# A change to a kernel

A Trainium2 kernel in raw Bass. Each change is traced through the code before it is run; then its result is given, and at the end why.

## The inputs

From the reference program:

~~~python
kernel_name = 'mk_dlrm_tower_d1_rec_r8_75e179'
~~~

The reference program's inputs, by name, type and shape:

~~~text
dense_ctx: float32 [2048, 16]
ids: int32 [2048, 40]
tbl_0: float32 [12500, 32]
tbl_1: float32 [125000, 32]
tbl_2: float32 [1000, 32]
tbl_3: float32 [1000, 32]
tbl_4: float32 [1250, 32]
tbl_5: float32 [1250, 32]
tbl_6: float32 [125000, 32]
tbl_7: float32 [1250, 32]
tbl_8: float32 [1250, 32]
tbl_9: float32 [1250, 32]
tbl_10: float32 [1250, 32]
tbl_11: float32 [12500, 32]
tbl_12: float32 [1000, 32]
tbl_13: float32 [1250, 32]
tbl_14: float32 [125000, 32]
tbl_15: float32 [1250, 32]
tbl_16: float32 [1250, 32]
tbl_17: float32 [1000, 32]
tbl_18: float32 [1250, 32]
tbl_19: float32 [1000, 32]
tbl_20: float32 [12500, 32]
tbl_21: float32 [12500, 32]
tbl_22: float32 [125000, 32]
tbl_23: float32 [12500, 32]
tbl_24: float32 [1000, 32]
tbl_25: float32 [1250, 32]
tbl_26: float32 [1250, 32]
tbl_27: float32 [125000, 32]
tbl_28: float32 [125000, 32]
tbl_29: float32 [12500, 32]
tbl_30: float32 [125000, 32]
tbl_31: float32 [1250, 32]
tbl_32: float32 [1000, 32]
tbl_33: float32 [1000, 32]
tbl_34: float32 [1000, 32]
tbl_35: float32 [1000, 32]
tbl_36: float32 [1000, 32]
tbl_37: float32 [1000, 32]
tbl_38: float32 [1000, 32]
tbl_39: float32 [1000, 32]
W_top1: float32 [32, 512]
b_top1: float32 [512]
W_top2: float32 [512, 256]
b_top2: float32 [256]
W_top3: float32 [256, 1]
L0_rec_W: float32 [780, 32, 32]
L0_rec_dense_w: float32 [780, 16]
L0_rec_dense_b: float32 [16]
L0_rec_gamma: float32 [16]
L0_rec_beta: float32 [16]
~~~

## The kernel

This version passes the check below. Parts that the changes do not touch are left out, as marked.

~~~python
import concourse.bass as bass
import concourse.mybir as mybir
from concourse.alu_op_type import AluOpType as ALU
from contextlib import ExitStack
F32 = mybir.dt.float32
I32 = mybir.dt.int32
BF16 = mybir.dt.bfloat16
FP16 = mybir.dt.float16
ACT = mybir.ActivationFunctionType
AX = mybir.AxisListType
FIELDS, EMB, DENSE, BATCH = 40, 32, 16, 2048
LN_EPS = 1e-3
SLOTS = 4
GROUPS = FIELDS // SLOTS
CB = 512
BT = CB // 128
CHUNKS = BATCH // CB
HID1, HID2 = 512, 256
M1, M2 = HID1 // 128, HID2 // 128
ROW = SLOTS * EMB
PICK_P = 128
PICKED = ((2, 3, 12, 17), (19, 24, 32, 33), (34, 35, 36, 37))
PG = len(PICKED)
GATHERED = (38, 39, 4, 5, 7, 8, 9, 10, 13, 15, 16, 18, 25, 26, 31, 0, 11, 20, 21, 23, 29, 1, 6, 14, 22, 27, 28, 30)
FIELD_AT = [f for g in PICKED for f in g] + list(GATHERED)
PICK_V = [[10 if f in (4, 5) else 8 for f in g] for g in PICKED]
V_AT = [[sum(v[:r]) for r in range(SLOTS)] for v in PICK_V]
V_SUM = [sum(v) for v in PICK_V]
STAGE_AT = [sum(V_SUM[:g]) * EMB for g in range(PG + 1)]
PARTS = 3
PAIRS = []
for _s in range(GROUPS):
# ... lines 33 to 35 left out
NP = len(PAIRS)
NH = 2 * NP
FIRST = [min(n for n, p in enumerate(PAIRS) if s in p[1:]) for s in range(GROUPS)]
DIAG = (((0, 1), (0, 2), (1, 3)), ((3, 0), (2, 1), (2, 3)))
W_START = [SLOTS * EMB * sum(1 if p[0] == "full" else 2 for p in PAIRS[:n]) for n in range(NP + 1)]
W_COLS = W_START[-1]
W_CUTS = [0] + [W_START[FIRST[s]] for s in (2, 4, 6, 8)] + [W_COLS]
T_RING = 3
U_RING = 6
X_RING = 12
X_COLS = 16
HOT_LEAD = 2
HOT_RING = 4
STAGE_SLOT = 3
assert STAGE_AT[-1] <= (X_RING - STAGE_SLOT) * BT * ROW
TURNS = CB // 32
COLS_AT = {FIRST[s] - 3: s for s in range(PG, GROUPS)}
PICK_AT = {11: (0, 0), 12: (0, 1), 13: (0, 2), 14: (0, 3), 26: (1, 0), 27: (1, 1), 29: (1, 2), 30: (1, 3),
           44: (2, 0), 45: (2, 1), 47: (2, 2), 48: (2, 3)}
PIECES = list(PICK_AT.values())
OWN_PICKS = {0: [(2, 0), (2, 1)], 1: [(2, 2), (2, 3)]}
OWN_HOTS = {(0, 0): [(2, 0)], (0, 1): [(2, 1)], (1, 0): [(2, 2)], (1, 1): [(2, 3)]}
DW_EARLY = 4 * 8
def piece_blocks(g, k):
    return [v for v in (2 * k, 2 * k + 1) if v < max(PICK_V[g])]
MLP_KINDS = [("rows", 0), ("turn", 0)] + [("layer1", m) for m in range(M1)] + [("layer2", m) for m in range(M2)] \
    + [("layer3", 0)]
MLP_STEPS = len(MLP_KINDS)
MLP_PLACES = ((2,), (15,), (16,), (17,), (18,), (19,), (20, 21, 22, 23), (36, 37, 38, 39), (41, 42))
MLP_NEEDS = {"turn": 0, "layer1": 1, "layer2": 1 + M1, "layer3": MLP_STEPS - 2}
LN_OPS, ROOT_OP = 10, 5
LN_AT = {3 + n + (1 if n > ROOT_OP else 0): n for n in range(LN_OPS)}
ROOT_AT = 3 + ROOT_OP + 1
def block_no(c, g, v):
    at = [(gg, vv) for gg, k in PIECES for vv in piece_blocks(gg, k)]
    return c * len(at) + at.index((g, v))
BLOCKS = sum(len(piece_blocks(*piece)) for piece in PIECES)
def by_vector(c, v):
    return c == 0 or v % 2 == 0
def hots_made(c, g, v, vector):
    n = block_no(c, g, v) + 1
    first = min(n, BLOCKS)
    rest = [by_vector(1, vv) for gg, k in PIECES for vv in piece_blocks(gg, k)]
    later = sum(rest[i % BLOCKS] == vector for i in range(max(n - BLOCKS, 0)))
    return (first if vector else 0) + later
def side_uses():
    out = [("pick", 0, 0), ("pick", 0, 1)]
    for c in range(CHUNKS):
        for p in range(NP):
            if c == 0 and p in OWN_PICKS:
                out += [("pick", 0, g) for g, k in OWN_PICKS[p] if k == 0]
            if c > 0:
                out += [("mlp", c - 1, n) for n, places in enumerate(MLP_PLACES) if places[0] == p]
            if c + 1 < CHUNKS and p in PICK_AT and PICK_AT[p][1] == 0:
                out.append(("pick", c + 1, PICK_AT[p][0]))
    return out
SIDE = side_uses()
def tower(nc, ids, pick_ids, wide_scratch, pick_tables, iota, base_rows, dense_ctx, table, w_pairs, dense_w, dense_b, gamma, beta, eye, group_sum,
          w1, b1, w2, b2, w3, out):
    ctx = ExitStack()
    with ctx:
        def sb(name, shape, dt=F32):
            return ctx.enter_context(nc.sbuf_tensor(name, shape, dt))
        def sem(name):
            return ctx.enter_context(nc.semaphore(name))
        index = sb("index", [128, GROUPS - PG, CHUNKS, TURNS], I32)
        base = sb("base", [128, GROUPS - PG])
        x_rows = sb("x_rows", [128, X_RING, TURNS, EMB])
        x_cols = sb("x_cols", [128, X_COLS, CB])
        w_sb = sb("w_sb", [128, W_COLS])
        parts = [sb(f"parts{g}", [PICK_P, PARTS, V_SUM[g] * EMB], BF16) for g in range(PG)]
        wide = sb("wide", [PICK_P, 2, SLOTS, CB], FP16)
        hot = sb("hot", [PICK_P, HOT_RING, SLOTS, CB], BF16)
        iota_sb = sb("iota_sb", [PICK_P, 2, 18])
        dw = sb("dw", [128, NH * 2, DENSE])
        u = sb("u", [128, U_RING, 2, CB])
        ident = sb("ident", [128, 128])
# ... lines 113 to 137 left out
        hid2 = sb("hid2", [128, M2, CB])
        y_row = sb("y_row", [1, CB])
        stage = x_rows[0:PICK_P, STAGE_SLOT:, :, :].rearrange("p a b n -> p (a b n)")
        tables_sb = [stage[:, STAGE_AT[g]:STAGE_AT[g + 1]] for g in range(PG)]
        t_ps = ctx.enter_context(nc.psum_tensor("t_ps", [128, T_RING, 2, CB], F32))
        side_ps = ctx.enter_context(nc.psum_tensor("side_ps", [128, CB], F32))
        h_ps = ctx.enter_context(nc.psum_tensor("h_ps", [128, CB], F32))
        def last_ps(n):
            return t_ps[:, n // 2 % T_RING, n % 2, :]
        index_in = [sem(f"index_in{i}") for i in range(2)]
        gathered = [[sem(f"gathered{i}_{s}") for s in range(PG, GROUPS)] for i in range(2)]
        ids_cast, iota_in = sem("ids_cast"), sem("iota_in")
        table_in = [sem(f"table_in{g}") for g in range(PG)]
        wide_in = [sem(f"wide_in{i}") for i in range(2)]
        part_high, part_rest, part_mid, part_low = sem("part_high"), sem("part_rest"), sem("part_mid"), sem("part_low")
        hot_dve, hot_square, hot_act, hot_used = sem("hot_dve"), sem("hot_square"), sem("hot_act"), sem("hot_used")
# ... lines 154 to 166 left out
        def half_no(c, p, half):
            return c * NH + 2 * p + half + 1
        def pair_no(c, p):
            return c * NP + p + 1
        def group_no(c, s):
            return c * PG + s + 1 if s < PG else c * (GROUPS - PG) + s - PG + 1
        def group_ok(s):
            return pick_ok if s < PG else cols_ok
        def mlp_no(c, n):
            return c * MLP_STEPS + n + 1
        def half_of(g, half):
            cut = V_AT[g][2] * EMB
            return slice(half * cut, cut if half == 0 else V_SUM[g] * EMB)
        def x_of(c, s):
            return (c * GROUPS + s) % X_COLS
        def ring_of(c, s):
            return (group_no(c, s) - 1) % X_RING
        @block.gpsimd
        def _(pool):
            pool.dma_start(wide_scratch, pick_ids).then_inc(ids_cast, 16)
            for c in range(CHUNKS):
                for s in range(PG, GROUPS):
                    if (c, s) == (0, PG):
                        pool.wait_ge(index_ok, 1)
                    if (c, s) == (0, PG + 1):
                        pool.wait_ge(index_ok, GROUPS - PG)
                    if (c, s) == (0, PG + STAGE_SLOT):
                        pool.wait_ge(part_low, 2 * PG)
                    if group_no(c, s) > X_RING:
                        pool.wait_ge(cols_ok, group_no(c, s) - X_RING)
                    for n in range(TURNS):
                        pool.indirect_dma_start(
                            x_rows[:, ring_of(c, s), n, :], None, table,
                            bass.IndirectOffsetOnAxis(ap=index[:, s - PG, c, n:n + 1], axis=0),
                        ).then_inc(gathered[c % 2][s - PG], 16)
        @block.sync
        def _(sp):
            def load_wide(c, g):
                n = c * PG + g
                if n >= 2:
                    cc, gg = divmod(n - 2, PG)
                    last = max(PICK_V[gg]) - 1
                    sp.wait_ge(hot_dve, hots_made(cc, gg, last, True))
                    if cc > 0:
                        sp.wait_ge(hot_act, hots_made(cc, gg, last, False))
                sp.dma_start(wide[:, n % 2, :, :].rearrange("p r n -> p (r n)"),
                             wide_scratch[n:n + 1, :].to_broadcast([PICK_P, SLOTS * CB])).then_inc(wide_in[n % 2], 16)
            sp.dma_start(index[:, 0, :, :], ids[:, 0, :, :]).then_inc(index_in[0], 16)
            sp.dma_start(base[:, :], base_rows).then_inc(index_in[0], 16)
            sp.dma_start(index[:, 1:, :, :], ids[:, 1:, :, :]).then_inc(index_in[1], 16)
            def load_table(g):
                sp.dma_start(tables_sb[g], pick_tables[:, STAGE_AT[g]:STAGE_AT[g + 1]]).then_inc(table_in[g], 16)
            def load_w(i):
                sp.dma_start(w_sb[:, W_CUTS[i]:W_CUTS[i + 1]], w_pairs[:, W_CUTS[i]:W_CUTS[i + 1]]).then_inc(w_in[i], 16)
            def load_dw(tiles, landed):
                for k in range(SLOTS):
                    src = dense_w[k:k + 1, tiles]
                    sp.dma_start(dw[k * EMB:(k + 1) * EMB, tiles, :],
                                 src.to_broadcast([EMB, src.shape[1], DENSE])).then_inc(landed, 16)
            load_table(0)
            sp.dma_start(iota_sb[:, :, :], iota).then_inc(iota_in, 16)
            sp.wait_ge(ids_cast, 16)
            load_wide(0, 0)
            load_table(1)
            load_wide(0, 1)
            load_w(0)
            load_dw(slice(0, DW_EARLY), dw_in)
            load_table(2)
            load_wide(0, 2)
            load_w(1)
            sp.dma_start(ident[:, :], eye).then_inc(ident_in, 16)
            load_w(2)
            load_dw(slice(DW_EARLY, None), dw_late_in)
            for i in range(3, len(W_CUTS) - 1):
                load_w(i)
            for dst, src in small:
                sp.dma_start(dst, src).then_inc(small_in, 16)
            for c in range(1, CHUNKS):
                for g in range(PG):
                    load_wide(c, g)
        @block.scalar
        def _(act):
            def cols_out(c, s):
                act.wait_ge(hot_used, block_no(c, s, max(PICK_V[s]) - 1) + 1)
                if c * GROUPS + s >= X_COLS:
                    act.wait_ge(u_ok, half_no((c * GROUPS + s - X_COLS) // GROUPS, NP - 1, 1))
                nc.scalar.activation(x_cols[:, x_of(c, s), :], side_ps[:, :], ACT.Copy).then_inc(pick_ok, 1)
            def split_high(g, half):
                act.wait_ge(table_in[g], 16)
                nc.scalar.activation(parts[g][:, 0, half_of(g, half)], tables_sb[g][:, half_of(g, half)], ACT.Copy)\
                  .then_inc(part_high, 1)
            def split_mid(g, half):
                act.wait_ge(part_rest, 2 * g + half + 1)
                nc.scalar.activation(parts[g][:, 1, half_of(g, half)], tables_sb[g][:, half_of(g, half)], ACT.Copy)\
                  .then_inc(part_mid, 1)
            def hots(c, g, v):
                n = block_no(c, g, v)
                if v <= 1:
                    act.wait_ge(wide_in[(c * PG + g) % 2], 16 * ((c * PG + g) // 2 + 1))
                if n >= HOT_RING:
                    act.wait_ge(hot_used, n - HOT_RING + 1)
                for half in (0, 1):
                    if v >= PICK_V[g][2 * half]:
                        continue
                    column = v + (8 if PICK_V[g][2 * half] == 10 else 0)
                    op = nc.scalar.activation(hot[:, n % HOT_RING, 2 * half:2 * half + 2, :],
                                              wide[:, (c * PG + g) % 2, 2 * half:2 * half + 2, :], ACT.Square,
                                              bias=iota_sb[:, 1, column:column + 1])
                op.then_inc(hot_square, 1)
                act.wait_ge(hot_square, hots_made(c, g, v, False))
                used = slice(0 if v < PICK_V[g][0] else 2, SLOTS)
                nc.scalar.activation(hot[:, n % HOT_RING, used, :], hot[:, n % HOT_RING, used, :], ACT.Relu,
                                     bias=1.0, scale=-1.0).then_inc(hot_act, 1)
            def sums_out(c):
                act.wait_ge(summed, pair_no(c, NP - 1))
                if c >= 1:
                    act.wait_ge(mlp_mm, mlp_no(c - 1, 0))
                nc.scalar.activation(h_sums[:, :], h_ps[:, :], ACT.Copy).then_inc(h_out, 1)
            def load_dense(c):
                if c >= 1:
                    act.wait_ge(mlp_mm, mlp_no(c - 1, 1))
                act.dma_start(z_rows[:, :, DENSE:2 * DENSE], dense_ctx[c].rearrange("(b p) n -> p b n", p=128))\
                   .then_inc(dense_in, 16)
            def norm_root(c):
                act.wait_ge(ln_op, c * LN_OPS + ROOT_OP + 1)
                nc.scalar.activation(ln_root[:, :], ln_ve[:, :], ACT.Sqrt).then_inc(root, 1)
            def mlp_step(c, n, ps):
                kind, m = MLP_KINDS[n]
                act.wait_ge(mlp_mm, mlp_no(c, n))
                if kind == "rows":
                    op = nc.scalar.activation(h_rows[:, :, :], ps[:, 0:BT * DENSE]
                                              .rearrange("p (b d) -> p b d", d=DENSE), ACT.Copy)
                elif kind == "turn":
                    op = nc.scalar.activation(z_cols[:, :], ps[0:2 * DENSE, :], ACT.Copy)
                elif kind == "layer1":
                    op = nc.scalar.activation(hid1[:, m, :], ps, ACT.Relu, bias=b1_sb[:, m:m + 1])
                elif kind == "layer2":
                    op = nc.scalar.activation(hid2[:, m, :], ps, ACT.Relu, bias=b2_sb[:, m:m + 1])
                else:
                    if c >= 1:
                        act.wait_ge(y_out, 16 * c)
                    op = nc.scalar.activation(y_row[:, :], ps[0:1, :], ACT.Copy)
                op.then_inc(mlp_act, 1)
                if kind == "layer3":
                    act.wait_ge(mlp_act, mlp_no(c, n))
                    act.dma_start(out[c:c + 1, :], y_row[:, :]).then_inc(y_out, 16)
            act.wait_ge(iota_in, 16)
            for g in range(PG):
                for half in (0, 1):
# ... lines 316 to 321 left out
            for c in range(CHUNKS):
                for p in range(NP):
                    if c == 0 and p in OWN_PICKS:
                        for g, k in OWN_PICKS[p]:
                            if k == (max(PICK_V[g]) - 1) // 2:
                                cols_out(0, g)
                    if c > 0:
                        if p == 1:
                            act.wait_ge(small_in, 16 * len(small))
                            sums_out(c - 1)
                            load_dense(c - 1)
                        if p == ROOT_AT:
                            norm_root(c - 1)
                        for n, places in enumerate(MLP_PLACES):
                            if p == places[-1]:
                                mlp_step(c - 1, n, side_ps[:, :])
                    if c + 1 < CHUNKS:
                        if p in PICK_AT and PICK_AT[p] == (PICK_AT[p][0], (max(PICK_V[PICK_AT[p][0]]) - 1) // 2):
                            cols_out(c + 1, PICK_AT[p][0])
                        if p + HOT_LEAD in PICK_AT:
                            g, k = PICK_AT[p + HOT_LEAD]
                            for v in piece_blocks(g, k):
                                if not by_vector(c + 1, v):
                                    hots(c + 1, g, v)
            sums_out(CHUNKS - 1)
            load_dense(CHUNKS - 1)
            for n in range(MLP_STEPS):
                mlp_step(CHUNKS - 1, n, last_ps(n))
                if n == 0:
                    norm_root(CHUNKS - 1)
            act.wait_ge(y_out, 16 * CHUNKS)
        @block.vector
        def _(dve):
            def multiply(c, p, half):
                kind, a, b = PAIRS[p]
                n = half_no(c, p, half) - 1
                dve.wait_ge(t_ok, n + 1)
                if p == 0 or max(a, b) > max(PAIRS[p - 1][1:]):
                    dve.wait_ge(group_ok(max(a, b)), group_no(c, max(a, b)))
                if n >= U_RING:
                    dve.wait_ge(summed, (n - U_RING) // 2 + 1)
                g = x_of(c, b if kind == "full" or half else a)
                nc.vector.tensor_tensor(u[:, n % U_RING], t_ps[:, n % T_RING],
                                        x_cols[:, g:g + 1, :].to_broadcast([128, 2, CB]), ALU.mult).then_inc(u_ok, 1)
            def cols(c, s):
                dve.wait_ge(gathered[c % 2][s - PG], 16 * TURNS * (c // 2 + 1))
                nc.vector.transpose(x_cols[:, x_of(c, s), :], x_rows[:, ring_of(c, s), :, :].rearrange("p n e -> p (n e)"))\
                  .then_inc(cols_ok, 1)
            def over_rows(ap):
                return ap.unsqueeze(1).to_broadcast([128, BT, DENSE])
            def over_dense(ap):
                return ap.unsqueeze(2).to_broadcast([128, BT, DENSE])
            def norm_op(c, n):
# ... lines 375 to 397 left out
                else:
                    op = nc.vector.tensor_tensor(z_rows[:, :, 0:DENSE], ln_g[:, :, :], over_rows(beta_b[:, :]), ALU.add)
                op.then_inc(ln_op, 1)
            def split_rest(g, half):
                dve.wait_ge(part_high, 2 * g + half + 1)
                nc.vector.tensor_tensor(tables_sb[g][:, half_of(g, half)], tables_sb[g][:, half_of(g, half)],
                                        parts[g][:, 0, half_of(g, half)], ALU.subtract).then_inc(part_rest, 1)
            def split_low(g, half):
                dve.wait_ge(part_mid, 2 * g + half + 1)
                nc.vector.tensor_tensor(parts[g][:, 2, half_of(g, half)], tables_sb[g][:, half_of(g, half)],
                                        parts[g][:, 1, half_of(g, half)], ALU.subtract).then_inc(part_low, 1)
            def hots(c, g, v):
                n = block_no(c, g, v)
                if v <= 1:
                    dve.wait_ge(wide_in[(c * PG + g) % 2], 16 * ((c * PG + g) // 2 + 1))
                if n >= HOT_RING:
                    dve.wait_ge(hot_used, n - HOT_RING + 1)
                if len(set(PICK_V[g])) == 1:
                    op = nc.vector.tensor_scalar(hot[:, n % HOT_RING, :, :], wide[:, (c * PG + g) % 2, :, :],
                                                 iota_sb[:, 0, v:v + 1], None, ALU.is_equal)
                else:
                    for half in (0, 1):
                        if v >= PICK_V[g][2 * half]:
                            continue
                        column = v + (8 if PICK_V[g][2 * half] == 10 else 0)
                        op = nc.vector.tensor_scalar(hot[:, n % HOT_RING, 2 * half:2 * half + 2, :],
                                                     wide[:, (c * PG + g) % 2, 2 * half:2 * half + 2, :],
                                                     iota_sb[:, 0, column:column + 1], None, ALU.is_equal)
                op.then_inc(hot_dve, 1)
            def field_rows(g):
                dve.wait_ge(index_in[min(g, 1)], 32 if g == 0 else 16)
                nc.vector.tensor_scalar(index[:, g, :, :], index[:, g, :, :], base[:, g:g + 1], None, ALU.add)\
                  .then_inc(index_ok, 1)
            for g in range(GROUPS - PG):
                field_rows(g)
            nc.vector.memset(h_ps[:, :], 0.0).then_inc(memset_ok, 1)
            nc.vector.memset(ones[:, :], 1.0).then_inc(memset_ok, 1)
            nc.vector.memset(ln_ve[:, :], 1.0).then_inc(memset_ok, 1)
            split_rest(0, 0)
            split_rest(0, 1)
            split_low(0, 0)
            split_low(0, 1)
            dve.wait_ge(iota_in, 16)
            for g in (0, 1):
                for v in range(max(PICK_V[g])):
                    hots(0, g, v)
                    if v in (2, 3, 4, 5):
                        (split_rest if v < 4 else split_low)(g + 1, v % 2)
            for c in range(CHUNKS):
                for p in range(NP):
                    for half in (0, 1):
                        multiply(c, p, half)
                        if c == 0:
                            for g, k in OWN_HOTS.get((p, half), []):
                                for v in piece_blocks(g, k):
                                    hots(0, g, v)
                    if p in COLS_AT:
                        cols(c, COLS_AT[p])
                    if c + 1 < CHUNKS and p + HOT_LEAD + 1 in PICK_AT:
                        g, k = PICK_AT[p + HOT_LEAD + 1]
                        for v in piece_blocks(g, k):
                            if by_vector(c + 1, v):
                                hots(c + 1, g, v)
                    if c > 0 and p in LN_AT:
                        if LN_AT[p] == 0:
                            dve.wait_ge(small_in, 16 * len(small))
                        norm_op(c - 1, LN_AT[p])
            for n in range(LN_OPS):
                norm_op(CHUNKS - 1, n)
        @block.tensor
        def _(pe):
            def side_free(use):
                at = SIDE.index(use)
                if at > 0:
                    kind, c, n = SIDE[at - 1]
                    if kind == "pick":
                        pe.wait_ge(pick_ok, group_no(c, n))
                    else:
                        pe.wait_ge(mlp_act, mlp_no(c, n))
            def pick(c, g, v):
                n = block_no(c, g, v)
                if by_vector(c, v):
                    pe.wait_ge(hot_dve, hots_made(c, g, v, True))
                else:
                    pe.wait_ge(hot_act, hots_made(c, g, v, False))
                for part in range(PARTS):
                    for r in range(SLOTS):
                        if v < PICK_V[g][r]:
                            at = (V_AT[g][r] + v) * EMB
                            last = nc.tensor.matmul(side_ps[r * EMB:(r + 1) * EMB, :], parts[g][:, part, at:at + EMB],
                                                    hot[:, n % HOT_RING, r, :], start=v == 0 and part == 0,
                                                    stop=v == PICK_V[g][r] - 1 and part == PARTS - 1)
                last.then_inc(hot_used, 1)
            def pick_piece(c, g, k):
                if k == 0:
                    side_free(("pick", c, g))
                for v in piece_blocks(g, k):
                    pick(c, g, v)
            def products(c, p, half):
                kind, a, b = PAIRS[p]
                n = half_no(c, p, half) - 1
                if n >= T_RING:
                    pe.wait_ge(u_ok, n - T_RING + 1)
                at = W_START[p]
                for i in range(2):
                    if kind == "full":
                        r = 2 * half + i
                        rows = slice(r * EMB, (r + 1) * EMB)
                        last = nc.tensor.matmul(t_ps[:, n % T_RING, i, :], w_sb[rows, at:at + ROW],
                                                x_cols[rows, x_of(c, a), :], start=True, stop=True)
                    else:
                        rows = slice(2 * i * EMB, 2 * (i + 1) * EMB)
                        w = at + half * ROW
                        last = nc.tensor.matmul(t_ps[:, n % T_RING, i, :], w_sb[rows, w:w + ROW],
                                                x_cols[rows, x_of(c, b if half else a), :], start=True, stop=True)
                last.then_inc(t_ok, 1)
            def sums(c, p):
                for half in (0, 1):
                    n = half_no(c, p, half) - 1
                    pe.wait_ge(u_ok, n + 1)
                    for i in range(2):
                        r = 2 * half + i
                        last = nc.tensor.matmul(h_ps[32 * r:32 * r + DENSE, :], dw[:, 4 * p + r, :],
                                                u[:, n % U_RING, i, :], start=p == 0, stop=p == NP - 1)
                last.then_inc(summed, 1)
            def mlp_step(c, n, ps, share=0, shares=1):
                kind, m = MLP_KINDS[n]
                if n >= 1 and share == 0:
                    pe.wait_ge(mlp_act, mlp_no(c, MLP_NEEDS[kind]))
                if kind == "rows":
                    pe.wait_ge(h_out, c + 1)
                    for bt in range(BT):
                        dst = ps[:, bt * DENSE:(bt + 1) * DENSE]
                        nc.tensor.matmul(dst, h_sums[:, bt * 128:(bt + 1) * 128], gsum[:, :], start=True, stop=False)
                        last = nc.tensor.matmul(dst, ones[:, :], db_row[:, :], start=False, stop=True)
                elif kind == "turn":
                    pe.wait_ge(ln_op, (c + 1) * LN_OPS)
                    pe.wait_ge(dense_in, 16 * (c + 1))
                    for bt in range(BT):
                        last = nc.tensor.transpose(ps[0:2 * DENSE, bt * 128:(bt + 1) * 128], z_rows[:, bt, :], ident[:, :])
                elif kind == "layer1":
                    last = nc.tensor.matmul(ps, w1_sb[:, m * 128:(m + 1) * 128], z_cols[:, :], start=True, stop=True)
                elif kind == "layer2":
                    for k in range(share * M1 // shares, (share + 1) * M1 // shares):
                        last = nc.tensor.matmul(ps, w2_sb[:, k, m * 128:(m + 1) * 128], hid1[:, k, :],
                                                start=k == 0, stop=k == M1 - 1)
                else:
                    for k in range(share * M2 // shares, (share + 1) * M2 // shares):
                        last = nc.tensor.matmul(ps[0:1, :], w3_sb[:, k:k + 1], hid2[:, k, :],
                                                start=k == 0, stop=k == M2 - 1)
                if share == shares - 1:
                    last.then_inc(mlp_mm, 1)
            for g in (0, 1):
                pe.wait_ge(part_low, 2 * (g + 1))
                for k in range(-(-max(PICK_V[g]) // 2)):
                    pick_piece(0, g, k)
            pe.wait_ge(memset_ok, 3)
            pe.wait_ge(pick_ok, group_no(0, 1))
            for c in range(CHUNKS):
                for p in range(NP):
                    if p == 0 or max(PAIRS[p][1:]) > max(PAIRS[p - 1][1:]):
                        pe.wait_ge(group_ok(max(PAIRS[p][1:])), group_no(c, max(PAIRS[p][1:])))
                    for i, at in enumerate(W_CUTS[:-1]):
                        if c == 0 and at == W_START[p]:
# ... lines 562 to 564 left out
                    if c > 0:
                        for n, places in enumerate(MLP_PLACES):
                            if p in places:
                                if p == places[0]:
                                    side_free(("mlp", c - 1, n))
                                mlp_step(c - 1, n, side_ps[:, :], places.index(p), len(places))
                    if c == 0 and p in OWN_PICKS:
                        for g, k in OWN_PICKS[p]:
                            if k == 0:
                                pe.wait_ge(part_low, 2 * (g + 1))
                            pick_piece(0, g, k)
                    if c + 1 < CHUNKS and p in PICK_AT:
                        pick_piece(c + 1, *PICK_AT[p])
                    if p > 0:
                        if c == 0 and p == 1:
                            pe.wait_ge(dw_in, 16 * SLOTS)
                        if c == 0 and 4 * (p - 1) == DW_EARLY:
                            pe.wait_ge(dw_late_in, 16 * SLOTS)
                        if c > 0 and p == 1:
                            pe.wait_ge(h_out, c)
                        sums(c, p - 1)
                    elif c > 0:
                        sums(c - 1, NP - 1)
                        if c == 1:
                            pe.wait_ge(small_in, 16 * len(small))
                            pe.wait_ge(ident_in, 16)
            sums(CHUNKS - 1, NP - 1)
            for n in range(MLP_STEPS):
                mlp_step(CHUNKS - 1, n, last_ps(n))
def kernel(**inputs):
# ... lines 595 to 597 left out
    arr = {k: np.asarray(v) for k, v in inputs.items()}
    w_in, dense_in = arr["L0_rec_W"], arr["L0_rec_dense_w"]
    w_pairs = np.zeros((SLOTS, EMB, W_COLS), np.float32)
    dense_w = np.zeros((SLOTS, NH * 2, DENSE), np.float32)
    def place(at, tile, fi, fj, r, s):
        lo, hi = min(fi, fj), max(fi, fj)
        pair = lo * (FIELDS - 1) - lo * (lo - 1) // 2 + hi - lo - 1
        w_pairs[r, :, at + s * EMB:at + (s + 1) * EMB] = w_in[pair] if fi < fj else w_in[pair].T
        dense_w[s, tile] = dense_in[pair]
# ... lines 607 to 617 left out
    all_rows = np.concatenate([arr[f"tbl_{f}"] for f in GATHERED])
    begins = np.cumsum([0] + [len(arr[f"tbl_{f}"]) for f in GATHERED[:-1]]).astype(np.int32)
    base = np.repeat(begins.reshape(GROUPS - PG, SLOTS).T, 32, axis=0).astype(np.float32)
    ids = arr["ids"].reshape(CHUNKS, TURNS, 32, FIELDS)[:, :, :, list(GATHERED)].reshape(CHUNKS, TURNS, 32, GROUPS - PG, SLOTS)
    ids = ids.transpose(4, 2, 3, 0, 1).reshape(128, GROUPS - PG, CHUNKS, TURNS)
    pick_tables = np.zeros((PICK_P, STAGE_AT[-1]), np.float32)
    for g, fields in enumerate(PICKED):
        for r, f in enumerate(fields):
            at, table = STAGE_AT[g] + V_AT[g][r] * EMB, arr[f"tbl_{f}"]
            padded = np.zeros((PICK_P * PICK_V[g][r], EMB), np.float32)
            padded[:len(table)] = table
            pick_tables[:, at:at + PICK_V[g][r] * EMB] = padded.reshape(PICK_P, -1)
    rows = np.concatenate([v * np.arange(PICK_P)[:, None] + np.arange(v)[None, :] for v in (8, 10)], axis=1)
    data = {
        "ids": ids,
        "pick_ids": arr["ids"][:, [f for g in PICKED for f in g]].reshape(CHUNKS, CB, PG, SLOTS).transpose(0, 2, 3, 1)
        .reshape(CHUNKS * PG, SLOTS * CB),
        "pick_tables": pick_tables,
        "iota": np.stack([rows, -rows], axis=1).astype(np.float32),
# ... lines 637 to 645 left out
        "group_sum": np.tile(np.eye(32, DENSE, dtype=np.float32), (SLOTS, 1)),
# ... lines 647 to 654 left out
    for name, a in data.items():
        arrays[f"in_{name}"] = np.ascontiguousarray(a)
        aps[name] = nc.dram_tensor(f"in_{name}", a.shape, mybir.dt.from_np(a.dtype), kind="ExternalInput").ap()
    out = nc.dram_tensor("out", (CHUNKS, CB), F32, kind="ExternalOutput").ap()
    wide_scratch = nc.dram_tensor("wide_scratch", (CHUNKS * PG, SLOTS * CB), FP16).ap()
# ... lines 660 to 665 left out
~~~

## The check

Each version is built for the chip and then run in the instruction-level simulator with its race detector on. The run must end, and the outputs must be finite and agree with the reference within bounds. A version can fail by a data race, a semaphore race, a deadlock, NaN or inf, wrong values, a read of memory that it has not written, or a refusal by the build. The simulator fills memory that was never written with NaN and refuses most reads of bytes that still belong to an earlier tile.

## Change 1, to the kernel above

~~~diff
--- before.py
+++ after.py
@@ -23,10 +23,8 @@
 PG = len(PICKED)
 GATHERED = (38, 39, 4, 5, 7, 8, 9, 10, 13, 15, 16, 18, 25, 26, 31, 0, 11, 20, 21, 23, 29, 1, 6, 14, 22, 27, 28, 30)
 FIELD_AT = [f for g in PICKED for f in g] + list(GATHERED)
-PICK_V = [[10 if f in (4, 5) else 8 for f in g] for g in PICKED]
-V_AT = [[sum(v[:r]) for r in range(SLOTS)] for v in PICK_V]
-V_SUM = [sum(v) for v in PICK_V]
-STAGE_AT = [sum(V_SUM[:g]) * EMB for g in range(PG + 1)]
+PICK_V = 8
+PART = SLOTS * PICK_V * EMB
 PARTS = 3
 PAIRS = []
 for _s in range(GROUPS):
@@ -47,35 +45,31 @@
 HOT_LEAD = 2
 HOT_RING = 4
 STAGE_SLOT = 3
-assert STAGE_AT[-1] <= (X_RING - STAGE_SLOT) * BT * ROW
+assert PG * PART <= (X_RING - STAGE_SLOT) * BT * ROW
 TURNS = CB // 32
 COLS_AT = {FIRST[s] - 3: s for s in range(PG, GROUPS)}
-PICK_AT = {11: (0, 0), 12: (0, 1), 13: (0, 2), 14: (0, 3), 26: (1, 0), 27: (1, 1), 29: (1, 2), 30: (1, 3),
-           44: (2, 0), 45: (2, 1), 47: (2, 2), 48: (2, 3)}
+PICK_AT = {p: (g, v) for g, at in enumerate((5, 29, 39)) for v, p in enumerate([*range(at, at + 4), *range(at + 5, at + 9)])}
 PIECES = list(PICK_AT.values())
-OWN_PICKS = {0: [(2, 0), (2, 1)], 1: [(2, 2), (2, 3)]}
-OWN_HOTS = {(0, 0): [(2, 0)], (0, 1): [(2, 1)], (1, 0): [(2, 2)], (1, 1): [(2, 3)]}
+OWN_PICKS = {0: [(2, 0), (2, 1), (2, 2), (2, 3)], 1: [(2, 4), (2, 5), (2, 6), (2, 7)]}
+OWN_HOTS = {(0, 0): [(2, 0), (2, 1)], (0, 1): [(2, 2), (2, 3)], (1, 0): [(2, 4), (2, 5)], (1, 1): [(2, 6), (2, 7)]}
 DW_EARLY = 4 * 8
-def piece_blocks(g, k):
-    return [v for v in (2 * k, 2 * k + 1) if v < max(PICK_V[g])]
 MLP_KINDS = [("rows", 0), ("turn", 0)] + [("layer1", m) for m in range(M1)] + [("layer2", m) for m in range(M2)] \
     + [("layer3", 0)]
 MLP_STEPS = len(MLP_KINDS)
-MLP_PLACES = ((2,), (15,), (16,), (17,), (18,), (19,), (20, 21, 22, 23), (36, 37, 38, 39), (41, 42))
+MLP_PLACES = ((2,), (15,), (16,), (17,), (18,), (19,), (20, 21, 22, 23), (24, 25, 26, 27), (28,))
 MLP_NEEDS = {"turn": 0, "layer1": 1, "layer2": 1 + M1, "layer3": MLP_STEPS - 2}
 LN_OPS, ROOT_OP = 10, 5
 LN_AT = {3 + n + (1 if n > ROOT_OP else 0): n for n in range(LN_OPS)}
 ROOT_AT = 3 + ROOT_OP + 1
 def block_no(c, g, v):
-    at = [(gg, vv) for gg, k in PIECES for vv in piece_blocks(gg, k)]
-    return c * len(at) + at.index((g, v))
-BLOCKS = sum(len(piece_blocks(*piece)) for piece in PIECES)
+    return c * BLOCKS + PIECES.index((g, v))
+BLOCKS = len(PIECES)
 def by_vector(c, v):
     return c == 0 or v % 2 == 0
 def hots_made(c, g, v, vector):
     n = block_no(c, g, v) + 1
     first = min(n, BLOCKS)
-    rest = [by_vector(1, vv) for gg, k in PIECES for vv in piece_blocks(gg, k)]
+    rest = [by_vector(1, vv) for gg, vv in PIECES]
     later = sum(rest[i % BLOCKS] == vector for i in range(max(n - BLOCKS, 0)))
     return (first if vector else 0) + later
 def side_uses():
@@ -83,7 +77,7 @@
     for c in range(CHUNKS):
         for p in range(NP):
             if c == 0 and p in OWN_PICKS:
-                out += [("pick", 0, g) for g, k in OWN_PICKS[p] if k == 0]
+                out += [("pick", 0, g) for g, v in OWN_PICKS[p] if v == 0]
             if c > 0:
                 out += [("mlp", c - 1, n) for n, places in enumerate(MLP_PLACES) if places[0] == p]
             if c + 1 < CHUNKS and p in PICK_AT and PICK_AT[p][1] == 0:
@@ -103,10 +97,10 @@
         x_rows = sb("x_rows", [128, X_RING, TURNS, EMB])
         x_cols = sb("x_cols", [128, X_COLS, CB])
         w_sb = sb("w_sb", [128, W_COLS])
-        parts = [sb(f"parts{g}", [PICK_P, PARTS, V_SUM[g] * EMB], BF16) for g in range(PG)]
+        parts = [sb(f"parts{g}", [PICK_P, PARTS, PART], BF16) for g in range(PG)]
         wide = sb("wide", [PICK_P, 2, SLOTS, CB], FP16)
         hot = sb("hot", [PICK_P, HOT_RING, SLOTS, CB], BF16)
-        iota_sb = sb("iota_sb", [PICK_P, 2, 18])
+        iota_sb = sb("iota_sb", [PICK_P, 2, PICK_V])
         dw = sb("dw", [128, NH * 2, DENSE])
         u = sb("u", [128, U_RING, 2, CB])
         ident = sb("ident", [128, 128])
@@ -138,7 +132,7 @@
         hid2 = sb("hid2", [128, M2, CB])
         y_row = sb("y_row", [1, CB])
         stage = x_rows[0:PICK_P, STAGE_SLOT:, :, :].rearrange("p a b n -> p (a b n)")
-        tables_sb = [stage[:, STAGE_AT[g]:STAGE_AT[g + 1]] for g in range(PG)]
+        tables_sb = [stage[:, g * PART:(g + 1) * PART] for g in range(PG)]
         t_ps = ctx.enter_context(nc.psum_tensor("t_ps", [128, T_RING, 2, CB], F32))
         side_ps = ctx.enter_context(nc.psum_tensor("side_ps", [128, CB], F32))
         h_ps = ctx.enter_context(nc.psum_tensor("h_ps", [128, CB], F32))
@@ -174,9 +168,8 @@
             return pick_ok if s < PG else cols_ok
         def mlp_no(c, n):
             return c * MLP_STEPS + n + 1
-        def half_of(g, half):
-            cut = V_AT[g][2] * EMB
-            return slice(half * cut, cut if half == 0 else V_SUM[g] * EMB)
+        def half_of(half):
+            return slice(half * PART // 2, (half + 1) * PART // 2)
         def x_of(c, s):
             return (c * GROUPS + s) % X_COLS
         def ring_of(c, s):
@@ -205,17 +198,16 @@
                 n = c * PG + g
                 if n >= 2:
                     cc, gg = divmod(n - 2, PG)
-                    last = max(PICK_V[gg]) - 1
-                    sp.wait_ge(hot_dve, hots_made(cc, gg, last, True))
+                    sp.wait_ge(hot_dve, hots_made(cc, gg, PICK_V - 1, True))
                     if cc > 0:
-                        sp.wait_ge(hot_act, hots_made(cc, gg, last, False))
+                        sp.wait_ge(hot_act, hots_made(cc, gg, PICK_V - 1, False))
                 sp.dma_start(wide[:, n % 2, :, :].rearrange("p r n -> p (r n)"),
                              wide_scratch[n:n + 1, :].to_broadcast([PICK_P, SLOTS * CB])).then_inc(wide_in[n % 2], 16)
             sp.dma_start(index[:, 0, :, :], ids[:, 0, :, :]).then_inc(index_in[0], 16)
             sp.dma_start(base[:, :], base_rows).then_inc(index_in[0], 16)
             sp.dma_start(index[:, 1:, :, :], ids[:, 1:, :, :]).then_inc(index_in[1], 16)
             def load_table(g):
-                sp.dma_start(tables_sb[g], pick_tables[:, STAGE_AT[g]:STAGE_AT[g + 1]]).then_inc(table_in[g], 16)
+                sp.dma_start(tables_sb[g], pick_tables[:, g * PART:(g + 1) * PART]).then_inc(table_in[g], 16)
             def load_w(i):
                 sp.dma_start(w_sb[:, W_CUTS[i]:W_CUTS[i + 1]], w_pairs[:, W_CUTS[i]:W_CUTS[i + 1]]).then_inc(w_in[i], 16)
             def load_dw(tiles, landed):
@@ -247,17 +239,17 @@
         @block.scalar
         def _(act):
             def cols_out(c, s):
-                act.wait_ge(hot_used, block_no(c, s, max(PICK_V[s]) - 1) + 1)
+                act.wait_ge(hot_used, block_no(c, s, PICK_V - 1) + 1)
                 if c * GROUPS + s >= X_COLS:
                     act.wait_ge(u_ok, half_no((c * GROUPS + s - X_COLS) // GROUPS, NP - 1, 1))
                 nc.scalar.activation(x_cols[:, x_of(c, s), :], side_ps[:, :], ACT.Copy).then_inc(pick_ok, 1)
             def split_high(g, half):
                 act.wait_ge(table_in[g], 16)
-                nc.scalar.activation(parts[g][:, 0, half_of(g, half)], tables_sb[g][:, half_of(g, half)], ACT.Copy)\
+                nc.scalar.activation(parts[g][:, 0, half_of(half)], tables_sb[g][:, half_of(half)], ACT.Copy)\
                   .then_inc(part_high, 1)
             def split_mid(g, half):
                 act.wait_ge(part_rest, 2 * g + half + 1)
-                nc.scalar.activation(parts[g][:, 1, half_of(g, half)], tables_sb[g][:, half_of(g, half)], ACT.Copy)\
+                nc.scalar.activation(parts[g][:, 1, half_of(half)], tables_sb[g][:, half_of(half)], ACT.Copy)\
                   .then_inc(part_mid, 1)
             def hots(c, g, v):
                 n = block_no(c, g, v)
@@ -265,17 +257,10 @@
                     act.wait_ge(wide_in[(c * PG + g) % 2], 16 * ((c * PG + g) // 2 + 1))
                 if n >= HOT_RING:
                     act.wait_ge(hot_used, n - HOT_RING + 1)
-                for half in (0, 1):
-                    if v >= PICK_V[g][2 * half]:
-                        continue
-                    column = v + (8 if PICK_V[g][2 * half] == 10 else 0)
-                    op = nc.scalar.activation(hot[:, n % HOT_RING, 2 * half:2 * half + 2, :],
-                                              wide[:, (c * PG + g) % 2, 2 * half:2 * half + 2, :], ACT.Square,
-                                              bias=iota_sb[:, 1, column:column + 1])
-                op.then_inc(hot_square, 1)
+                nc.scalar.activation(hot[:, n % HOT_RING, :, :], wide[:, (c * PG + g) % 2, :, :], ACT.Square,
+                                     bias=iota_sb[:, 1, v:v + 1]).then_inc(hot_square, 1)
                 act.wait_ge(hot_square, hots_made(c, g, v, False))
-                used = slice(0 if v < PICK_V[g][0] else 2, SLOTS)
-                nc.scalar.activation(hot[:, n % HOT_RING, used, :], hot[:, n % HOT_RING, used, :], ACT.Relu,
+                nc.scalar.activation(hot[:, n % HOT_RING, :, :], hot[:, n % HOT_RING, :, :], ACT.Relu,
                                      bias=1.0, scale=-1.0).then_inc(hot_act, 1)
             def sums_out(c):
                 act.wait_ge(summed, pair_no(c, NP - 1))
@@ -322,8 +307,8 @@
             for c in range(CHUNKS):
                 for p in range(NP):
                     if c == 0 and p in OWN_PICKS:
-                        for g, k in OWN_PICKS[p]:
-                            if k == (max(PICK_V[g]) - 1) // 2:
+                        for g, v in OWN_PICKS[p]:
+                            if v == PICK_V - 1:
                                 cols_out(0, g)
                     if c > 0:
                         if p == 1:
@@ -336,13 +321,10 @@
                             if p == places[-1]:
                                 mlp_step(c - 1, n, side_ps[:, :])
                     if c + 1 < CHUNKS:
-                        if p in PICK_AT and PICK_AT[p] == (PICK_AT[p][0], (max(PICK_V[PICK_AT[p][0]]) - 1) // 2):
+                        if p in PICK_AT and PICK_AT[p][1] == PICK_V - 1:
                             cols_out(c + 1, PICK_AT[p][0])
-                        if p + HOT_LEAD in PICK_AT:
-                            g, k = PICK_AT[p + HOT_LEAD]
-                            for v in piece_blocks(g, k):
-                                if not by_vector(c + 1, v):
-                                    hots(c + 1, g, v)
+                        if p + HOT_LEAD in PICK_AT and not by_vector(c + 1, PICK_AT[p + HOT_LEAD][1]):
+                            hots(c + 1, *PICK_AT[p + HOT_LEAD])
             sums_out(CHUNKS - 1)
             load_dense(CHUNKS - 1)
             for n in range(MLP_STEPS):
@@ -400,30 +382,20 @@
                 op.then_inc(ln_op, 1)
             def split_rest(g, half):
                 dve.wait_ge(part_high, 2 * g + half + 1)
-                nc.vector.tensor_tensor(tables_sb[g][:, half_of(g, half)], tables_sb[g][:, half_of(g, half)],
-                                        parts[g][:, 0, half_of(g, half)], ALU.subtract).then_inc(part_rest, 1)
+                nc.vector.tensor_tensor(tables_sb[g][:, half_of(half)], tables_sb[g][:, half_of(half)],
+                                        parts[g][:, 0, half_of(half)], ALU.subtract).then_inc(part_rest, 1)
             def split_low(g, half):
                 dve.wait_ge(part_mid, 2 * g + half + 1)
-                nc.vector.tensor_tensor(parts[g][:, 2, half_of(g, half)], tables_sb[g][:, half_of(g, half)],
-                                        parts[g][:, 1, half_of(g, half)], ALU.subtract).then_inc(part_low, 1)
+                nc.vector.tensor_tensor(parts[g][:, 2, half_of(half)], tables_sb[g][:, half_of(half)],
+                                        parts[g][:, 1, half_of(half)], ALU.subtract).then_inc(part_low, 1)
             def hots(c, g, v):
                 n = block_no(c, g, v)
                 if v <= 1:
                     dve.wait_ge(wide_in[(c * PG + g) % 2], 16 * ((c * PG + g) // 2 + 1))
                 if n >= HOT_RING:
                     dve.wait_ge(hot_used, n - HOT_RING + 1)
-                if len(set(PICK_V[g])) == 1:
-                    op = nc.vector.tensor_scalar(hot[:, n % HOT_RING, :, :], wide[:, (c * PG + g) % 2, :, :],
-                                                 iota_sb[:, 0, v:v + 1], None, ALU.is_equal)
-                else:
-                    for half in (0, 1):
-                        if v >= PICK_V[g][2 * half]:
-                            continue
-                        column = v + (8 if PICK_V[g][2 * half] == 10 else 0)
-                        op = nc.vector.tensor_scalar(hot[:, n % HOT_RING, 2 * half:2 * half + 2, :],
-                                                     wide[:, (c * PG + g) % 2, 2 * half:2 * half + 2, :],
-                                                     iota_sb[:, 0, column:column + 1], None, ALU.is_equal)
-                op.then_inc(hot_dve, 1)
+                nc.vector.tensor_scalar(hot[:, n % HOT_RING, :, :], wide[:, (c * PG + g) % 2, :, :],
+                                        iota_sb[:, 0, v:v + 1], None, ALU.is_equal).then_inc(hot_dve, 1)
             def field_rows(g):
                 dve.wait_ge(index_in[min(g, 1)], 32 if g == 0 else 16)
                 nc.vector.tensor_scalar(index[:, g, :, :], index[:, g, :, :], base[:, g:g + 1], None, ALU.add)\
@@ -439,7 +411,7 @@
             split_low(0, 1)
             dve.wait_ge(iota_in, 16)
             for g in (0, 1):
-                for v in range(max(PICK_V[g])):
+                for v in range(PICK_V):
                     hots(0, g, v)
                     if v in (2, 3, 4, 5):
                         (split_rest if v < 4 else split_low)(g + 1, v % 2)
@@ -448,16 +420,12 @@
                     for half in (0, 1):
                         multiply(c, p, half)
                         if c == 0:
-                            for g, k in OWN_HOTS.get((p, half), []):
-                                for v in piece_blocks(g, k):
-                                    hots(0, g, v)
+                            for g, v in OWN_HOTS.get((p, half), []):
+                                hots(0, g, v)
                     if p in COLS_AT:
                         cols(c, COLS_AT[p])
-                    if c + 1 < CHUNKS and p + HOT_LEAD + 1 in PICK_AT:
-                        g, k = PICK_AT[p + HOT_LEAD + 1]
-                        for v in piece_blocks(g, k):
-                            if by_vector(c + 1, v):
-                                hots(c + 1, g, v)
+                    if c + 1 < CHUNKS and p + HOT_LEAD + 1 in PICK_AT and by_vector(c + 1, PICK_AT[p + HOT_LEAD + 1][1]):
+                        hots(c + 1, *PICK_AT[p + HOT_LEAD + 1])
                     if c > 0 and p in LN_AT:
                         if LN_AT[p] == 0:
                             dve.wait_ge(small_in, 16 * len(small))
@@ -475,6 +443,8 @@
                     else:
                         pe.wait_ge(mlp_act, mlp_no(c, n))
             def pick(c, g, v):
+                if v == 0:
+                    side_free(("pick", c, g))
                 n = block_no(c, g, v)
                 if by_vector(c, v):
                     pe.wait_ge(hot_dve, hots_made(c, g, v, True))
@@ -482,17 +452,11 @@
                     pe.wait_ge(hot_act, hots_made(c, g, v, False))
                 for part in range(PARTS):
                     for r in range(SLOTS):
-                        if v < PICK_V[g][r]:
-                            at = (V_AT[g][r] + v) * EMB
-                            last = nc.tensor.matmul(side_ps[r * EMB:(r + 1) * EMB, :], parts[g][:, part, at:at + EMB],
-                                                    hot[:, n % HOT_RING, r, :], start=v == 0 and part == 0,
-                                                    stop=v == PICK_V[g][r] - 1 and part == PARTS - 1)
+                        at = (PICK_V * r + v) * EMB
+                        last = nc.tensor.matmul(side_ps[r * EMB:(r + 1) * EMB, :], parts[g][:, part, at:at + EMB],
+                                                hot[:, n % HOT_RING, r, :], start=v == 0 and part == 0,
+                                                stop=v == PICK_V - 1 and part == PARTS - 1)
                 last.then_inc(hot_used, 1)
-            def pick_piece(c, g, k):
-                if k == 0:
-                    side_free(("pick", c, g))
-                for v in piece_blocks(g, k):
-                    pick(c, g, v)
             def products(c, p, half):
                 kind, a, b = PAIRS[p]
                 n = half_no(c, p, half) - 1
@@ -549,8 +513,8 @@
                     last.then_inc(mlp_mm, 1)
             for g in (0, 1):
                 pe.wait_ge(part_low, 2 * (g + 1))
-                for k in range(-(-max(PICK_V[g]) // 2)):
-                    pick_piece(0, g, k)
+                for v in range(PICK_V):
+                    pick(0, g, v)
             pe.wait_ge(memset_ok, 3)
             pe.wait_ge(pick_ok, group_no(0, 1))
             for c in range(CHUNKS):
@@ -569,12 +533,12 @@
                                     side_free(("mlp", c - 1, n))
                                 mlp_step(c - 1, n, side_ps[:, :], places.index(p), len(places))
                     if c == 0 and p in OWN_PICKS:
-                        for g, k in OWN_PICKS[p]:
-                            if k == 0:
+                        for g, v in OWN_PICKS[p]:
+                            if v == 0:
                                 pe.wait_ge(part_low, 2 * (g + 1))
-                            pick_piece(0, g, k)
+                            pick(0, g, v)
                     if c + 1 < CHUNKS and p in PICK_AT:
-                        pick_piece(c + 1, *PICK_AT[p])
+                        pick(c + 1, *PICK_AT[p])
                     if p > 0:
                         if c == 0 and p == 1:
                             pe.wait_ge(dw_in, 16 * SLOTS)
@@ -620,14 +584,14 @@
     base = np.repeat(begins.reshape(GROUPS - PG, SLOTS).T, 32, axis=0).astype(np.float32)
     ids = arr["ids"].reshape(CHUNKS, TURNS, 32, FIELDS)[:, :, :, list(GATHERED)].reshape(CHUNKS, TURNS, 32, GROUPS - PG, SLOTS)
     ids = ids.transpose(4, 2, 3, 0, 1).reshape(128, GROUPS - PG, CHUNKS, TURNS)
-    pick_tables = np.zeros((PICK_P, STAGE_AT[-1]), np.float32)
+    pick_tables = np.zeros((PICK_P, PG * PART), np.float32)
     for g, fields in enumerate(PICKED):
         for r, f in enumerate(fields):
-            at, table = STAGE_AT[g] + V_AT[g][r] * EMB, arr[f"tbl_{f}"]
-            padded = np.zeros((PICK_P * PICK_V[g][r], EMB), np.float32)
+            at, table = (g * SLOTS + r) * PICK_V * EMB, arr[f"tbl_{f}"]
+            padded = np.zeros((PICK_P * PICK_V, EMB), np.float32)
             padded[:len(table)] = table
-            pick_tables[:, at:at + PICK_V[g][r] * EMB] = padded.reshape(PICK_P, -1)
-    rows = np.concatenate([v * np.arange(PICK_P)[:, None] + np.arange(v)[None, :] for v in (8, 10)], axis=1)
+            pick_tables[:, at:at + PICK_V * EMB] = padded.reshape(PICK_P, -1)
+    rows = PICK_V * np.arange(PICK_P)[:, None] + np.arange(PICK_V)[None, :]
     data = {
         "ids": ids,
         "pick_ids": arr["ids"][:, [f for g in PICKED for f in g]].reshape(CHUNKS, CB, PG, SLOTS).transpose(0, 2, 3, 1)
~~~

### Trace

1. Hunks in order.
 - Constants: `PICK_V` goes from nested lists to 8; `PART = SLOTS * PICK_V * EMB`; `V_AT`, `V_SUM`, `STAGE_AT` go.
 - `PICK_AT` now maps one place to one block, with starts 5, 29, 39; `OWN_PICKS`, `OWN_HOTS` list blocks; `piece_blocks` goes; `MLP_PLACES` entries 7 and 8 move to 24..27 and 28.
 - `block_no`, `BLOCKS`, `hots_made`, `side_uses` are rewritten per block.
 - `parts`, `iota_sb`, `tables_sb`, `half_of` and the table and wide loads get new sizes or arguments.
 - ACT: `cols_out`, splits, and `hots` with one Square and one Relu over all four slots; loop conditions.
 - DVE: splits, `hots`, loops.
 - PE: `side_free` moves into `pick`; `pick_piece` goes; loops.
 - Host: `pick_tables`, `rows`.

2. Values. `PICKED` holds neither 4 nor 5, so every old `PICK_V[g][r]` was 8, every `V_SUM` 32, and `STAGE_AT` 0, 1024, 2048, 3072. New `PART` = 4*8*32 = 1024. The assert is 3072 <= 9*4*128 = 4608. `half_of` gives 0:512 and 512:1024, as before. `parts` keeps its size and `iota_sb` shrinks from 36 to 16 floats, so space does not grow.

3. Host layout. Does a column still name the same table row? `at = (g * SLOTS + r) * PICK_V * EMB` is g*1024 + r*256. The padded table [1024, 32] reshapes to [128, 256], so partition q, columns 32v.. hold row 8q+v. `rows` is 8q+v, shape [128, 8]; the stack gives [128, 2, 8], the shape of `iota_sb`. PE reads `at = (PICK_V * r + v) * EMB`, the same column. Closed.

4. Block numbers. `PICK_AT` is 5..8, 10..13 for g=0; 29..32, 34..37 for g=1; 39..42, 44..47 for g=2. `PIECES` has 24 entries in (g, v) order, so `block_no(c, g, v)` = 24c+8g+v. The old expansion gave that number too. `BLOCKS` is defined after the function but before any call. `PAIRS` is partly left out; 45 group pairs plus 5 diagonal ones make NP = 50 (40 fields have 780 pairs), and the passing code already used place 48. Place 47 is reached.

5. Are the hot counts right? For chunk 1, g=0, v=7: n = 32, `first` = 24, later vector blocks = 4, so `hots_made(...,True)` is 28 and `False` is 4. DVE has made 24 plus v=0,2,4,6; ACT v=1,3,5,7. Both match. `hot_square` and `hot_act` get one increment each per ACT block, with `act.wait_ge(hot_square, ...)` between the Square and the Relu that reads it.

6. Hot ring, first trips. DVE makes the block of place p+3, even v, in chunk c+1; ACT makes the block of p+2, odd v. In chunk 0 at DVE p=2, block 24 waits `hot_used` >= 21, so block 20 = (0,2,4). PE picks it at p=1. ACT at p=4 makes block 25 for place 6 and waits for 22, also p=1. Slot 25%4 = 1 was last written by DVE for block 21; the `hot_used` wait follows PE's wait on `hot_dve` for that block, so the cross-engine overwrite is ordered.

7. Middle trips. Block v=4 of g=0 (place 10) is made at DVE p=7 and needs v=0, picked at 5. v=6 (place 12), made at DVE p=9, needs v=2 at place 7. ACT p=9 makes v=5 (place 11) and needs v=1 at 6. At the join, block 8g=16 (place 39) is made at DVE p=36 and needs block 12 at place 34; block 18 (41), at p=38, needs 14 at 36. ACT at p=40 makes v=3 for place 42 and needs block 15 at 37. Last: ACT p=45 makes v=7 for 47, needing v=3 at 42. Every needed pick is at a place PE passes without the block being waited for.

8. Own blocks of chunk 0. After multiply (0,0) DVE makes blocks 16, 17; after (0,1) 18, 19; after (1,0) 20, 21; after (1,1) 22, 23. PE at p=0 picks 16..19 and at p=1 20..23. Block 20 waits `hot_used` >= 17, met at p=0. This is the old grouping of two blocks per k, and `cols_out(0, 2)` stays at p=1 because `v == PICK_V - 1` is there. The place of `products` in the PE loop is in left-out lines, which the change does not edit.

9. Could the picks at 5..13, now beside the norm ops, close a cycle? ACT p=9 `norm_root` waits for norm op 5, DVE p=8. DVE at p=8 makes no hot, since place 11 is v=5 and odd; its multiply needs PE to get past pick at 7. That pick, v=2, was made by DVE at p=4. Place 8, v=3, was made by ACT at p=6. Nothing needed by DVE p=8 comes from ACT at 9 or later. The next ACT block, v=5, is issued after the root and needed only at 11. DVE op 6 is at p=10. No cycle.

10. `side_ps`, one bank. Uses in a chunk c of 1 or 2: rows at 2, pick g0 5..13, turn 15, layers 16..27, layer3 28, pick g1 29..37, pick g2 39..47. No ranges overlap. `side_uses` yields that order; for chunk 3 the picks drop out there and in the loops. Each first access calls `side_free`: place 5 waits on mlp 0, 15 on `pick_ok` of (c+1,0), 29 on mlp 8, 39 on (c+1,1). `cols_out` reads after `hot_used` of v=7. The moved call at `if v == 0` precedes the first matmul, and in the preamble (0,1,0) waits for `pick_ok` 1. The ACT preamble copy is in left-out lines, unedited.

11. Accumulation. `start=v == 0 and part == 0` for each r writes its own 32-partition quadrant. The Trainium skill's PSUM page says clearing covers the bank on the quadrants written, so four open groups in different quadrants do not clear each other. Nothing else writes the bank from v=0 to v=7.

12. Earlier MLP. Layer2 m=1 has four shares over M1 = 4, one k each. Layer3 at 28 has share 0 of 1, so k = 0, 1, start and stop both set. It waits `mlp_act` >= 9(c-1)+8 for layer2 m=1, which ACT does at place 27. `turn` at 15 waits for norm op 9, DVE p=13. ACT's layer3 at p=28 precedes its v=1 block for place 30; PE reaches 28 without it.

13. Earlier writes into `x_cols`. `cols_out(1, 0)` at p=13 writes slot 10, never occupied. `cols_out(2, 0)` writes slot 20%16 = 4, held by (0,4), and waits `u_ok` >= 100, all of chunk 0, satisfiable in chunk 1. `cols_out(3, 2)` writes slot 0, held by (1,6), and waits for chunk 1. `u_ok` follows `t_ok`, so PE's reads are over too. Current-chunk slots differ: chunk 1 uses 10..15, 0..3.

14. Wide ring. n=3 (chunk 1, g0) is now needed at DVE p=2; SP waits `hot_dve` >= 16, done in the preamble. The reader waits `wide_in[1]` >= 32. n=5 reuses that slot after `hot_dve` 28 and `hot_act` 4. n=4 waits for the own blocks, 24. No SP wait depends on a load queued behind it, and two loads on one semaphore are separated by the readers' completion.

15. New operands. The ACT Square is [128, 4, 512] SBUF to SBUF with a [128,1] bias; its result is 0 for a match and at least 1 otherwise, so Relu of 1-x gives 1 or 0. The DVE compare is the form the old code used when all sizes agree. Removed names `V_AT`, `V_SUM`, `STAGE_AT`, `piece_blocks` have no printed use left.

16. Weighing. No step yields a fault. The riskiest new access is the early `cols_out` copy and `side_ps` reuse at places 5..15, closed by `side_free` with `pe.wait_ge(pick_ok, group_no(c, n))` and the `u_ok` wait. The forecast is that the version passes, with the left-out lines as the remaining doubt.

Verdict before the run: it passes the check (chance of passing: 95 in 100).

### Result

The version passed the check. It also gave the right result on a Trainium2 chip.

## Why change 1 passed

A near version deadlocked:

~~~text
DeadlockException: Deadlock detected!
simulate(): machine quiescent with 49 timeline(s) still parked — deadlock:
  core 0 I-1456: parked on SemWait { wait: SyncWait { sync_type: semaphore, id: 127, ant_name: Some("hot_dve"), wait_mode: sem_ge_imm, wait_value: Some(24), wait_reg: None }, receive_overhead_ns: 0 }
  core 0 I-1510: parked on SemWait { wait: SyncWait { sync_type: semaphore, id: 130, ant_name: Some("hot_used"), wait_mode: sem_ge_imm, wait_value: Some(24), wait_reg: None }, receive_overhead_ns: 8 }
[cut]
~~~

From that version to this one:

~~~diff
--- before.py
+++ after.py
@@ -49,5 +49,5 @@
 TURNS = CB // 32
 COLS_AT = {FIRST[s] - 3: s for s in range(PG, GROUPS)}
-PICK_AT = {p: (g, v) for g, at in enumerate((3, 29, 39)) for v, p in enumerate([*range(at, at + 4), *range(at + 5, at + 9)])}
+PICK_AT = {p: (g, v) for g, at in enumerate((5, 29, 39)) for v, p in enumerate([*range(at, at + 4), *range(at + 5, at + 9)])}
 PIECES = list(PICK_AT.values())
 OWN_PICKS = {0: [(2, 0), (2, 1), (2, 2), (2, 3)], 1: [(2, 4), (2, 5), (2, 6), (2, 7)]}
~~~

The most breakable place is the first chunk-1 hot block on the vector queue. `block_no` gives it 24, so `dve.wait_ge(hot_used, n - HOT_RING + 1)` asks for 21: block 20 must have been picked. Block 20 is made by the same queue, after `multiply(0, 1, 0)`. DVE makes the block of place `p + HOT_LEAD + 1`, that is p + 3. With start 5 in `PICK_AT`, block 24 is issued at p=2, after blocks 20 to 23.

With start 3, block 24 falls at p=0, ahead of block 20. `hot_dve` stands at 20, and PE has picked 16 to 19, so `hot_used` stands at 20. PE needs `hot_dve` 21, while DVE needs `hot_used` 21: a cycle.

The printed waits on 24 are likely bystanders: `load_wide(1, 1)` on SP (`hot_dve`) and `cols_out(0, 2)` on ACT (`hot_used`). The pair at 21 would be in the cut part. The deciding rule comes from the code, with the skill's statement that the VectorE queue is strict FIFO: a parked wait holds all later vector work, including the block that would release it. Start 4 would put block 24 at p=1, still after block 23; not run.

The trace in hindsight. Steps 6 and 8 hold the deciding facts: block 24 waits for 21 at DVE p=2, and blocks 20 to 23 are made around p=1. Step 6 names only PE's pick of block 20, and no step joins this to DVE's own issue order. Step 16 ranks the `side_ps` reuse as riskiest, whereas the near version broke on the hot ring. Step 4 inferred NP = 50 from partly left-out `PAIRS` lines, and steps 8 and 10 relied on unedited left-out lines in the PE and ACT loops. The pass settles those doubts for these inputs, and the chip run also gave the right result.

To carry over. When work for the next chunk is moved earlier on an in-order queue, check that the ring slot it waits for does not depend on a block the same queue issues later, especially where the first chunk has its own extra blocks.
